# Rebalancing the transpose work between engines, moving output stores to the ScalarE queue, and reordering the per-batch pipeline

A Trainium2 kernel in raw Bass, reviewed for correctness before it was run.

## The reference

~~~python
import numpy as np
import jax
import jax.numpy as jnp
def _softmax(x, axis=-1):
    return jax.nn.softmax(x, axis=axis)
def _gelu(x):
    return jax.nn.gelu(x, approximate=True)
def _silu(x):
    return jax.nn.silu(x)
def _sigmoid(x):
    return jax.nn.sigmoid(x)
def _layernorm(x, axis=-1, eps=1e-05):
    m = jnp.mean(x, axis=axis, keepdims=True)
    v = jnp.var(x, axis=axis, keepdims=True)
    return (x - m) / jnp.sqrt(v + eps)
def _scatter_add(tgt, idx, src, axis=0):
    return tgt.at[idx].add(src)
def _segment_sum(src, seg, n):
    return jax.ops.segment_sum(src, seg, n)
kernel_name = 'mk_xattn_seq_d1_seqx_r4_fa4a87'
def setup_inputs(seed: int=0):
    np.random.seed(seed)
    _w = jnp.asarray
    def _rec_inputs():
        import jax
        import jax.numpy as jnp
        _rk = jax.random.key(seed)
        x = -0.000125 + 0.9999 * jax.random.normal(jax.random.fold_in(_rk, 1), (16, 128, 1024), jnp.float32)
        _lenS = 128 - jax.random.randint(jax.random.fold_in(_rk, 7), (16,), 0, max(1, 128 // 4) + 1, jnp.int32)
        _lenS2 = 128 - jax.random.randint(jax.random.fold_in(_rk, 8), (16,), 0, max(1, 128 // 4) + 1, jnp.int32)
        _ctx_4096P = jax.random.normal(jax.random.fold_in(_rk, 11), (16, 16, 1024), jnp.float32)
        _ctx_4096c = jax.random.dirichlet(jax.random.fold_in(_rk, 511), 0.3 * jnp.ones((16,), jnp.float32), (16, 128))
        _ctx_4096t = jnp.einsum('bsk,bkd->bsd', _ctx_4096c, _ctx_4096P)
        _ctx_4096t = _ctx_4096t * jax.lax.rsqrt(jnp.mean(jnp.square(_ctx_4096t)) + 1e-12) * 0.953939
        ctx_4096 = -1.52775e-05 + 0.999936 * (_ctx_4096t + 0.3 * jax.random.normal(jax.random.fold_in(_rk, 611), (16, 128, 1024), jnp.float32))
        return (x, ctx_4096)
    x, ctx_4096 = _rec_inputs()
    def _L0_xattn_setup():
        import jax, jax.numpy as jnp
        import numpy as np
        B, C, N, H = (16, 128, 1024, 8)
        key = jax.random.key(seed)
        ks = jax.random.split(key, 10)
        s = 0.02
        return {'rgb_emb': jax.random.normal(ks[0], (B, C, N), jnp.float32), 'geo_emb': jax.random.normal(ks[1], (B, C, N), jnp.float32), 'wq_rgb': jax.random.normal(ks[2], (C, C), jnp.float32) * s, 'wk_rgb': jax.random.normal(ks[3], (C, C), jnp.float32) * s, 'wv_rgb': jax.random.normal(ks[4], (C, C), jnp.float32) * s, 'wq_point': jax.random.normal(ks[5], (C, C), jnp.float32) * s, 'wk_point': jax.random.normal(ks[6], (C, C), jnp.float32) * s, 'wv_point': jax.random.normal(ks[7], (C, C), jnp.float32) * s, 'proj_r2p': jax.random.normal(ks[8], (C, C), jnp.float32) * s, 'proj_p2r': jax.random.normal(ks[9], (C, C), jnp.float32) * s}
    _L0_xattn_all = _L0_xattn_setup()
    _L0_xattn_in = {k: v for k, v in _L0_xattn_all.items() if k in ('wq_rgb', 'wk_rgb', 'wv_rgb', 'wq_point', 'wk_point', 'wv_point', 'proj_r2p', 'proj_p2r')}
    del _L0_xattn_all
    return {'x': x, 'ctx_4096': ctx_4096, 'L0_xattn_wq_rgb': _L0_xattn_in['wq_rgb'], 'L0_xattn_wk_rgb': _L0_xattn_in['wk_rgb'], 'L0_xattn_wv_rgb': _L0_xattn_in['wv_rgb'], 'L0_xattn_wq_point': _L0_xattn_in['wq_point'], 'L0_xattn_wk_point': _L0_xattn_in['wk_point'], 'L0_xattn_wv_point': _L0_xattn_in['wv_point'], 'L0_xattn_proj_r2p': _L0_xattn_in['proj_r2p'], 'L0_xattn_proj_p2r': _L0_xattn_in['proj_p2r']}
def reference(x, ctx_4096, L0_xattn_wq_rgb, L0_xattn_wk_rgb, L0_xattn_wv_rgb, L0_xattn_wq_point, L0_xattn_wk_point, L0_xattn_wv_point, L0_xattn_proj_r2p, L0_xattn_proj_p2r):
    import jax
    import jax.numpy as jnp
    def _L0_xattn_ref(rgb_emb, geo_emb, wq_rgb, wk_rgb, wv_rgb, wq_point, wk_point, wv_point, proj_r2p, proj_p2r):
        import jax, jax.numpy as jnp
        import numpy as np
        B, C, N, H = (16, 128, 1024, 8)
        rgb = jnp.transpose(rgb_emb, (0, 2, 1))
        geo = jnp.transpose(geo_emb, (0, 2, 1))
        b, n, c = rgb.shape
        d = c // H
        scale = d ** (-0.5)
        def heads(x, w):
            return (x @ w.T).reshape(b, n, H, d).transpose(0, 2, 1, 3)
        def xca(q, k, v):
            attn = jax.nn.softmax(jnp.einsum('bhni,bhnj->bhij', q, k) * scale, axis=-1)
            out = jnp.einsum('bhnd,bhde->bhne', v, attn)
            return out.transpose(0, 2, 1, 3).reshape(b, n, c)
        res_p2r = xca(heads(rgb, wq_rgb), heads(geo, wk_point), heads(geo, wv_point)) @ proj_p2r.T
        res_r2p = xca(heads(geo, wq_point), heads(rgb, wk_rgb), heads(rgb, wv_rgb)) @ proj_r2p.T
        rgb_att = jnp.transpose(rgb + res_p2r, (0, 2, 1))
        geo_att = jnp.transpose(geo + res_r2p, (0, 2, 1))
        return rgb_att + geo_att
    x = _L0_xattn_ref(x, ctx_4096, L0_xattn_wq_rgb, L0_xattn_wk_rgb, L0_xattn_wv_rgb, L0_xattn_wq_point, L0_xattn_wk_point, L0_xattn_wv_point, L0_xattn_proj_r2p, L0_xattn_proj_p2r)
    return x
_drawn_inputs = setup_inputs
def setup_inputs(seed=0):
    import zlib
    import numpy as np
    out = dict(_drawn_inputs(seed))
    spreads = {}
    factors = {'L0_xattn_wq_rgb': 8.0,
     'L0_xattn_wk_rgb': 8.0,
     'L0_xattn_wv_rgb': 5.733,
     'L0_xattn_wq_point': 8.0,
     'L0_xattn_wk_point': 8.0,
     'L0_xattn_wv_point': 6.041,
     'L0_xattn_proj_r2p': 5.559,
     'L0_xattn_proj_p2r': 5.836}
    for name, (base, spread) in spreads.items():
        noise = np.random.default_rng([zlib.crc32(name.encode()), seed]).standard_normal(out[name].shape)
        drawn = base * np.exp(spread * noise) if base else spread * noise
        out[name] = jnp.asarray(drawn.astype(out[name].dtype))
    for name, factor in factors.items():
        out[name] = (out[name] * factor).astype(out[name].dtype)
    return out
~~~

## The kernel before

This version passed the check below.

~~~python
from contextlib import ExitStack
import concourse.bass as bass
from concourse import mybir
F32 = mybir.dt.float32
F32R = mybir.dt.float32r
ALU = mybir.AluOpType
ACT = mybir.ActivationFunctionType
P = 128
HEADS = 8
TILE = 128
BANK = 512
QUAD = 32
RAW_SLOTS = 6
SPLIT_SLOTS = 3
OUT_SLOTS = 4
PAIRS = 2
OFF_HEAD = -3.0e38
WARM = 42
WQR, WKR, WKP, WQP, PP, PR, WVP, WVR = range(8)
VECTOR_PAIRS = ((4, 5), (7, 8), (10, 11), (13, 14))
def bass_cross_channel_attention(nc: bass.Bass, x, ctx, weights, out):
    B, C, N = x.shape
    D = C // HEADS
    SCALE = float(D) ** -0.5
    HALF = N // 2
    TILES = N // TILE
    QUADS = P // QUAD
    on_vector = [b for pair in VECTOR_PAIRS for b in pair]
    on_tensor = [b for b in range(B) if b not in on_vector]
    assert C == P and HALF == BANK and B == 16 and on_tensor[0] == 0
    with ExitStack() as stack:
        def sb(name, shape, dt=F32):
            return stack.enter_context(nc.sbuf_tensor(name, shape, dt))
        def psum(name, shape):
            return stack.enter_context(nc.psum_tensor(name, shape, F32))
        def sem(name):
            return stack.enter_context(nc.semaphore(name))
        xz = sb("xz", [P, PAIRS, 2, N])
        gz = sb("gz", [P, PAIRS, 2, N])
        xt = sb("xt", [P, 2, N])
        gt = sb("gt", [P, 2, N])
        x_raw = sb("x_raw", [P, RAW_SLOTS, N])
        g_raw = sb("g_raw", [P, RAW_SLOTS, N])
        x_hi = sb("x_hi", [P, SPLIT_SLOTS, N], F32R)
        x_lo = sb("x_lo", [P, SPLIT_SLOTS, N], F32R)
        g_hi = sb("g_hi", [P, SPLIT_SLOTS, N], F32R)
        g_lo = sb("g_lo", [P, SPLIT_SLOTS, N], F32R)
        out_sb = sb("out_sb", [P, OUT_SLOTS, N])
        gram_hi = sb("gram_hi", [P, P], F32R)
        gram_lo = sb("gram_lo", [P, P], F32R)
        uv = sb("uv", [P, 2, P])
        scores = sb("scores", [P, 2, P])
        min_neg = sb("min_neg", [P, 2])
        expd = sb("expd", [P, 2, P])
        row_sum = sb("row_sum", [P, 2])
        row_inv = sb("row_inv", [P, 2])
        probs = sb("probs", [P, 2, P])
        y_sb = sb("y_sb", [P, 2, P])
        t_hi = sb("t_hi", [P, 2, 2, P], F32R)
        t_lo = sb("t_lo", [P, 2, 2, P], F32R)
        w_sb = sb("w_sb", [P, 8, P])
        wu_hi = sb("wu_hi", [P, 2, P], F32R)
        wu_lo = sb("wu_lo", [P, 2, P], F32R)
        warm = sb("warm", [P, P], mybir.dt.bfloat16)
        ident2 = sb("ident2", [P, 2, P])
        head_mask = sb("head_mask", [P, P])
        out_ps = psum("out_ps", [P, N])
        xt_ps = psum("xt_ps", [P, BANK])
        gt_ps = psum("gt_ps", [P, BANK])
        gram_bank = psum("gram_bank", [P, BANK])
        uv_bank = psum("uv_bank", [P, BANK])
        sy_bank = psum("sy_bank", [P, BANK])
        t_bank = psum("t_bank", [P, BANK])
        gram_ps = gram_bank[:, 0:P]
        uv_ps = uv_bank[:, 0:2 * P]
        s_ps = sy_bank[:, 0:2 * P]
        y_ps = sy_bank[:, 2 * P:4 * P]
        t_ps = t_bank[:, 0:2 * P]
        x_first = sem("x_first")
        g_first = sem("g_first")
        xz_loaded = [sem(f"xz_loaded{s}") for s in range(PAIRS)]
        gz_loaded = [sem(f"gz_loaded{s}") for s in range(PAIRS)]
        x_loaded = [sem(f"x_loaded{s}") for s in range(RAW_SLOTS)]
        g_loaded = [sem(f"g_loaded{s}") for s in range(RAW_SLOTS)]
        out_stored = [sem(f"out_stored{s}") for s in range(OUT_SLOTS)]
        last_stored = [sem(f"last_stored{half}") for half in range(2)]
        w_loaded = sem("w_loaded")
        wu_loaded = sem("wu_loaded")
        warm_ready = sem("warm_ready")
        wu_hi_ready = sem("wu_hi_ready")
        wu_lo_ready = sem("wu_lo_ready")
        ident_ready = sem("ident_ready")
        mask_ready = sem("mask_ready")
        xt_done = sem("xt_done")
        gt_done = sem("gt_done")
        xt_copied = sem("xt_copied")
        xt_turned = sem("xt_turned")
        gt_ready = sem("gt_ready")
        gram_done = sem("gram_done")
        gram_hi_ready = sem("gram_hi_ready")
        gram_lo_ready = sem("gram_lo_ready")
        uv_done = sem("uv_done")
        uv_copied = sem("uv_copied")
        s_done = sem("s_done")
        s_masked = sem("s_masked")
        exp_done = sem("exp_done")
        inv_done = sem("inv_done")
        probs_ready = sem("probs_ready")
        y_done = sem("y_done")
        y_copied = sem("y_copied")
        t_done = sem("t_done")
        t_summed = sem("t_summed")
        t_hi_ready = sem("t_hi_ready")
        t_lo_ready = sem("t_lo_ready")
        x_hi_ready = sem("x_hi_ready")
        g_hi_ready = sem("g_hi_ready")
        x_lo_ready = sem("x_lo_ready")
        g_lo_ready = sem("g_lo_ready")
        half_done = sem("half_done")
        half_copied = sem("half_copied")
        x_turn = x.rearrange("b (a k) (q m) -> q k (b a) m", a=QUADS, q=QUADS)
        g_turn = ctx.rearrange("b (a k) (q m) -> q k (b a) m", a=QUADS, q=QUADS)
        def load_turned(eng, src, dst, loaded, pair, quads):
            first = VECTOR_PAIRS[pair][0]
            for q in quads:
                into = dst[q * QUAD:(q + 1) * QUAD, pair % PAIRS, :, :]
                eng.dma_start(into.rearrange("p e (a m) -> p (e a) m", a=QUADS),
                              src[q][:, QUADS * first:QUADS * (first + 2), :]).then_inc(loaded[pair % PAIRS], 16)
        def pair_turned(eng, pair):
            eng.wait_ge(xt_turned, 4 * pair + 4)
            eng.wait_ge(gt_ready, 2 * VECTOR_PAIRS[pair][1] + 2)
        def x_turned_half(eng, b, half):
            if b in on_vector:
                eng.wait_ge(xt_turned, 2 * on_vector.index(b) + 1 + half)
            else:
                eng.wait_ge(xt_copied, 2 * on_tensor.index(b) + 1 + half)
        def plain_loaded(eng, b, loaded):
            eng.wait_ge(loaded[b % RAW_SLOTS], 16 * (b // RAW_SLOTS) + 16)
        block = stack.enter_context(nc.Block())
        @block.gpsimd
        def _(pool):
            nc.gpsimd.memset(ident2[:, :, :], 0.0).then_inc(ident_ready, 1)
            pool.wait_ge(ident_ready, 1)
            nc.gpsimd.affine_select(out=ident2[:, :, :], in_=ident2[:, :, :], compare_op=ALU.not_equal, fill=1.0,
                                    base=0, pattern=[[0, 2], [-1, P]], channel_multiplier=1).then_inc(ident_ready, 1)
            nc.gpsimd.memset(head_mask[:, :], 0.0).then_inc(mask_ready, 1)
            pool.wait_ge(mask_ready, 1)
            mask = head_mask[:, :].rearrange("p (h d) -> p h d", h=HEADS)
            nc.gpsimd.affine_select(out=mask, in_=mask, compare_op=ALU.is_ge, fill=OFF_HEAD, base=0,
                                    pattern=[[-D, HEADS], [0, D]], channel_multiplier=1).then_inc(mask_ready, 1)
            pool.wait_ge(mask_ready, 2)
            nc.gpsimd.affine_select(out=mask, in_=mask, compare_op=ALU.is_ge, fill=OFF_HEAD, base=D - 1,
                                    pattern=[[D, HEADS], [0, D]], channel_multiplier=-1).then_inc(mask_ready, 1)
            for b in range(B):
                raw_slot, slot = b % RAW_SLOTS, b % SPLIT_SLOTS
                if b >= SPLIT_SLOTS:
                    pool.wait_ge(half_done, 2 * (b - SPLIT_SLOTS) + 2)
                pool.wait_ge(x_hi_ready, b + 1)
                nc.gpsimd.tensor_tensor(x_lo[:, slot, :], x_raw[:, raw_slot, :], x_hi[:, slot, :].bitcast(F32),
                                        ALU.subtract).then_inc(x_lo_ready, 1)
                pool.wait_ge(g_hi_ready, b + 1)
                nc.gpsimd.tensor_tensor(g_lo[:, slot, :], g_raw[:, raw_slot, :], g_hi[:, slot, :].bitcast(F32),
                                        ALU.subtract).then_inc(g_lo_ready, 1)
        @block.sync
        def _(sp):
            def load_plain(b):
                slot = b % RAW_SLOTS
                sp.dma_start(x_raw[:, slot, :], x[b]).then_inc(x_loaded[slot], 16)
                sp.dma_start(g_raw[:, slot, :], ctx[b]).then_inc(g_loaded[slot], 16)
            def store(b):
                sp.wait_ge(half_copied, 2 * b + 2)
                sp.dma_start(out[b], out_sb[:, b % OUT_SLOTS, :]).then_inc(out_stored[b % OUT_SLOTS], 16)
            first, second = slice(0, HALF), slice(HALF, N)
            sp.dma_start(x_raw[:, 0, first], x[0][:, first]).then_inc(x_first, 16)
            sp.dma_start(g_raw[:, 0, first], ctx[0][:, first]).then_inc(g_first, 16)
            sp.dma_start(x_raw[:, 0, second], x[0][:, second]).then_inc(x_loaded[0], 16)
            sp.dma_start(g_raw[:, 0, second], ctx[0][:, second]).then_inc(g_loaded[0], 16)
            load_plain(1)
            sp.dma_start(w_sb[:, WQR:WKR + 1, :], weights[:, WQR:WKR + 1, :]).then_inc(wu_loaded, 16)
            load_plain(2)
            sp.dma_start(w_sb[:, WKP:, :], weights[:, WKP:, :]).then_inc(w_loaded, 16)
            load_plain(3)
            load_turned(sp, x_turn, xz, xz_loaded, 0, (0, 2, 1, 3))
            load_turned(sp, g_turn, gz, gz_loaded, 0, (0, 2, 1, 3))
            load_plain(4)
            load_turned(sp, x_turn, xz, xz_loaded, 1, (0, 1))
            load_turned(sp, g_turn, gz, gz_loaded, 1, (0, 1))
            load_plain(5)
            for i in range(3, B + 3):
                for pair in range(PAIRS, len(VECTOR_PAIRS)):
                    if i == VECTOR_PAIRS[pair - PAIRS][1] + 1:
                        pair_turned(sp, pair - PAIRS)
                        load_turned(sp, x_turn, xz, xz_loaded, pair, (0, 1))
                        load_turned(sp, g_turn, gz, gz_loaded, pair, (0, 1))
                if i + 3 < B:
                    sp.wait_ge(x_lo_ready, i - 2)
                    sp.wait_ge(g_lo_ready, i - 2)
                    load_plain(i + 3)
                if i >= 4:
                    store(i - 4)
            for half in range(2):
                sp.wait_ge(half_copied, 2 * B - 1 + half)
                cols = slice(half * HALF, (half + 1) * HALF)
                sp.dma_start(out[B - 1][:, cols], out_sb[:, (B - 1) % OUT_SLOTS, cols]).then_inc(last_stored[half], 16)
            for s in range(OUT_SLOTS):
                sp.wait_ge(out_stored[s], 16 * len(range(s, B - 1, OUT_SLOTS)))
            for half in range(2):
                sp.wait_ge(last_stored[half], 16)
        @block.tensor
        def _(pe):
            def turn(b, half, raw, first_loaded, loaded, ps, done):
                if b == 0 and half == 0:
                    pe.wait_ge(first_loaded, 16)
                else:
                    plain_loaded(pe, b, loaded)
                for t in range(TILES // 2):
                    cols = slice(half * HALF + t * TILE, half * HALF + (t + 1) * TILE)
                    last = nc.tensor.transpose(ps[:, t * TILE:(t + 1) * TILE], raw[:, b % RAW_SLOTS, cols],
                                               ident2[:, 0, :])
                last.then_inc(done, 1)
            def turn_half(b, half):
                n = on_tensor.index(b)
                if n or half:
                    pe.wait_ge(xt_copied, 2 * n + half)
                turn(b, half, x_raw, x_first, x_loaded, xt_ps, xt_done)
                if n or half:
                    pe.wait_ge(gt_ready, 2 * b + 1 if half else 2 * on_tensor[n - 1] + 2)
                turn(b, half, g_raw, g_first, g_loaded, gt_ps, gt_done)
            def gram_half(b, half):
                x_turned_half(pe, b, half)
                pe.wait_ge(gt_ready, 2 * b + 1 + half)
                if half == 0 and b >= 1:
                    pe.wait_ge(gram_lo_ready, b)
                for t in range(half * TILES // 2, (half + 1) * TILES // 2):
                    cols = slice(t * TILE, (t + 1) * TILE)
                    last = nc.tensor.matmul(gram_ps, xt[:, b % 2, cols], gt[:, b % 2, cols], start=(t == 0),
                                            stop=(t == TILES - 1))
                if half == 1:
                    last.then_inc(gram_done, 1)
            def last_parts(b, half, first=0, end=6):
                slot = b % SPLIT_SLOTS
                cols = slice(half * HALF, (half + 1) * HALF)
                parts = [(t_hi, 0, x_hi), (t_hi, 1, g_hi), (t_hi, 0, x_lo), (t_hi, 1, g_lo), (t_lo, 0, x_hi), (t_lo, 1, g_hi)]
                if half == 0:
                    pe.wait_ge(t_hi_ready, b + 1)
                if first == 0 and b >= 1:
                    pe.wait_ge(half_copied, 2 * (b - 1) + 1 + half)
                for n in range(first, end):
                    w, which, moving = parts[n]
                    if half == 0 and n == 2:
                        pe.wait_ge(x_lo_ready, b + 1)
                        pe.wait_ge(g_lo_ready, b + 1)
                    if half == 0 and n == 4:
                        pe.wait_ge(t_lo_ready, b + 1)
                    last = nc.tensor.matmul(out_ps[:, cols], w[:, b % 2, which, :], moving[:, slot, cols], start=(n == 0),
                                            stop=(n == len(parts) - 1))
                if end == len(parts):
                    last.then_inc(half_done, 1)
            pe.wait_ge(warm_ready, 1)
            for _ in range(WARM):
                nc.tensor.matmul(out_ps[:, 0:P], warm[:, :], warm[:, :], start=True, stop=True)
            pe.wait_ge(ident_ready, 2)
            for i in range(B + 4):
                g, s, y, l = i - 1, i - 2, i - 3, i - 4
                if l >= 0:
                    if l != B - 2:
                        last_parts(l, 0)
                    if l < B - 3 or l == B - 1:
                        last_parts(l, 1)
                if 0 <= s < B:
                    pe.wait_ge(gram_lo_ready, s + 1)
                    if s == 0:
                        pe.wait_ge(wu_lo_ready, 1)
                    else:
                        pe.wait_ge(uv_copied, s)
                    nc.tensor.matmul(uv_ps, gram_hi[:, :], wu_hi[:, :, :], start=True, stop=False)
                    nc.tensor.matmul(uv_ps, gram_hi[:, :], wu_lo[:, :, :], start=False, stop=False)
                    nc.tensor.matmul(uv_ps, gram_lo[:, :], wu_hi[:, :, :], start=False, stop=True).then_inc(uv_done, 1)
                if i in on_tensor:
                    turn_half(i, 0)
                if 0 <= y < B:
                    if y >= 1:
                        pe.wait_ge(y_copied, y)
                    pe.wait_ge(probs_ready, y + 1)
                    for a, wv in enumerate((WVP, WVR)):
                        last = nc.tensor.matmul(y_ps[:, a * P:(a + 1) * P], probs[:, a, :], w_sb[:, wv, :],
                                                start=True, stop=True)
                    last.then_inc(y_done, 1)
                if i == B + 2:
                    last_parts(B - 2, 1, 0, 3)
                if 0 <= g < B:
                    gram_half(g, 0)
                if 0 <= y < B:
                    pe.wait_ge(y_copied, y + 1)
                    if y >= 1:
                        pe.wait_ge(t_lo_ready, y)
                    nc.tensor.matmul(t_ps[:, 0:P], y_sb[:, 1, :], w_sb[:, PR, :], start=True, stop=True)
                    nc.tensor.matmul(t_ps[:, P:2 * P], y_sb[:, 0, :], w_sb[:, PP, :], start=True,
                                     stop=True).then_inc(t_done, 1)
                if i == B + 2:
                    last_parts(B - 2, 1, 3, 6)
                if i in on_tensor:
                    turn_half(i, 1)
                if 0 <= g < B:
                    gram_half(g, 1)
                if 0 <= s < B:
                    pe.wait_ge(uv_copied, s + 1)
                    if s == 0:
                        pe.wait_ge(w_loaded, 16)
                    else:
                        pe.wait_ge(s_masked, 2 * s)
                    nc.tensor.matmul(s_ps[:, 0:P], uv[:, 0, :], w_sb[:, WKP, :], start=True, stop=True)
                    nc.tensor.matmul(s_ps[:, P:2 * P], w_sb[:, WQP, :], uv[:, 1, :], start=True,
                                     stop=True).then_inc(s_done, 1)
                if i == B + 1:
                    last_parts(B - 3, 1)
                    last_parts(B - 2, 0)
        @block.scalar
        def _(act):
            def split_hi(b, raw, loaded, hi, hi_ready):
                plain_loaded(act, b, loaded)
                if b == 0:
                    act.wait_ge(x_first, 16)
                    act.wait_ge(g_first, 16)
                if b >= SPLIT_SLOTS:
                    act.wait_ge(half_done, 2 * (b - SPLIT_SLOTS) + 2)
                nc.scalar.copy(hi[:, b % SPLIT_SLOTS, :], raw[:, b % RAW_SLOTS, :]).then_inc(hi_ready, 1)
            def evacuate(b, half):
                act.wait_ge(half_done, 2 * b + 1 + half)
                if half == 0 and b >= OUT_SLOTS:
                    act.wait_ge(out_stored[b % OUT_SLOTS], 16 * (b // OUT_SLOTS))
                cols = slice(half * HALF, (half + 1) * HALF)
                nc.scalar.copy(out_sb[:, b % OUT_SLOTS, cols], out_ps[:, cols]).then_inc(half_copied, 1)
            def copy_xt(b, half):
                act.wait_ge(xt_done, 2 * on_tensor.index(b) + 1 + half)
                if b >= 2:
                    act.wait_ge(gram_done, b - 1)
                nc.scalar.copy(xt[:, b % 2, half * HALF:(half + 1) * HALF], xt_ps[:, :]).then_inc(xt_copied, 1)
            issued_in = {3 if pair < PAIRS else VECTOR_PAIRS[pair - PAIRS][1] + 1: pair
                         for pair in range(1, len(VECTOR_PAIRS))}
            for i in range(B + 4):
                s, y, l = i - 2, i - 3, i - 4
                pair = issued_in.get(i)
                if 0 <= s < B:
                    act.wait_ge(gram_done, s + 1)
                    if s >= 1:
                        act.wait_ge(uv_done, s)
                    nc.scalar.copy(gram_hi[:, :], gram_ps).then_inc(gram_hi_ready, 1)
                if 0 <= y < B:
                    if y >= 1:
                        act.wait_ge(probs_ready, y)
                    for a in range(2):
                        act.wait_ge(s_masked, 2 * y + 1 + a)
                        nc.scalar.activation(expd[:, a, :], scores[:, a, :], ACT.Exp,
                                             bias=min_neg[:, a:a + 1], scale=-1.0,
                                             accum_out=row_sum[:, a:a + 1]).then_inc(exp_done, 1)
                if 0 <= s < B:
                    split_hi(s, x_raw, x_loaded, x_hi, x_hi_ready)
                if pair is not None:
                    if pair >= PAIRS:
                        pair_turned(act, pair - PAIRS)
                    load_turned(act, x_turn, xz, xz_loaded, pair, (2,))
                if l >= 0:
                    evacuate(l, 0)
                if pair is not None:
                    load_turned(act, g_turn, gz, gz_loaded, pair, (2,))
                if l >= 0 and l not in (B - 3, B - 2):
                    evacuate(l, 1)
                if 0 <= s < B:
                    act.wait_ge(uv_done, s + 1)
                    if s >= 1:
                        act.wait_ge(s_done, s)
                    nc.scalar.copy(uv[:, :, :], uv_ps.rearrange("p (a c) -> p a c", a=2)).then_inc(uv_copied, 1)
                if i in on_tensor:
                    copy_xt(i, 0)
                if pair is not None:
                    load_turned(act, x_turn, xz, xz_loaded, pair, (3,))
                if 0 <= s < B:
                    split_hi(s, g_raw, g_loaded, g_hi, g_hi_ready)
                if 0 <= y < B:
                    act.wait_ge(t_summed, y + 1)
                    if y >= 2:
                        act.wait_ge(half_done, 2 * y - 2)
                    nc.scalar.copy(t_hi[:, y % 2, :, :], t_ps.rearrange("p (a c) -> p a c", a=2)).then_inc(t_hi_ready, 1)
                if l in (B - 3, B - 2):
                    evacuate(l, 1)
                if i in on_tensor:
                    copy_xt(i, 1)
                if pair is not None:
                    load_turned(act, g_turn, gz, gz_loaded, pair, (3,))
                if i == 1:
                    act.wait_ge(wu_loaded, 16)
                    nc.scalar.copy(wu_hi[:, :, :], w_sb[:, WQR:WKR + 1, :]).then_inc(wu_hi_ready, 1)
        @block.vector
        def _(dve):
            def turn_half(b, half, src, loaded, dst, turned):
                n = on_vector.index(b)
                pair, at = n // 2, n % 2
                dve.wait_ge(loaded[pair % PAIRS], 64 * (pair // PAIRS) + 64)
                dve.wait_ge(gram_done, b - 1)
                blocks = src[:, pair % PAIRS, at, :].rearrange("p (a j i) -> p j a i", a=QUADS, i=QUAD)
                first = half * TILES // 2
                cols = slice(half * HALF, (half + 1) * HALF)
                nc.vector.transpose(dst[:, b % 2, cols].rearrange("p (j a k) -> p j a k", a=QUADS, k=QUAD),
                                    blocks[:, first:first + TILES // 2, :, :]).then_inc(turned, 1)
            def copy_gt(b, half):
                dve.wait_ge(gt_done, 2 * on_tensor.index(b) + 1 + half)
                if b >= 2:
                    dve.wait_ge(gram_done, b - 1)
                nc.vector.tensor_copy(gt[:, b % 2, half * HALF:(half + 1) * HALF], gt_ps[:, :]).then_inc(gt_ready, 1)
            nc.vector.memset(warm[:, :], 0.0).then_inc(warm_ready, 1)
            dve.wait_ge(ident_ready, 2)
            dve.wait_ge(mask_ready, 3)
            t_both = t_ps.rearrange("p (a c) -> p a c", a=2)
            for i in range(B + 3):
                g, y = i - 2, i - 3
                small_on = 0 <= y < B
                if small_on:
                    dve.wait_ge(s_done, y + 1)
                    for a in range(2):
                        nc.vector.tensor_tensor_reduce(out=scores[:, a, :], in0=s_ps[:, a * P:(a + 1) * P],
                                                       in1=head_mask[:, :], scale=-SCALE, scalar=3.0e38, op0=ALU.add,
                                                       op1=ALU.min, accum_out=min_neg[:, a:a + 1]).then_inc(s_masked, 1)
                if i == 2:
                    dve.wait_ge(wu_hi_ready, 1)
                    nc.vector.tensor_tensor(wu_lo[:, :, :], w_sb[:, WQR:WKR + 1, :], wu_hi[:, :, :].bitcast(F32),
                                            ALU.subtract).then_inc(wu_lo_ready, 1)
                if 0 <= g < B:
                    dve.wait_ge(gram_hi_ready, g + 1)
                    if g >= 1:
                        dve.wait_ge(uv_done, g)
                    nc.vector.tensor_tensor(gram_lo[:, :], gram_ps, gram_hi[:, :].bitcast(F32),
                                            ALU.subtract).then_inc(gram_lo_ready, 1)
                if i in on_vector:
                    turn_half(i, 0, xz, xz_loaded, xt, xt_turned)
                if small_on:
                    dve.wait_ge(exp_done, 2 * y + 2)
                    nc.vector.reciprocal(row_inv[:, :], row_sum[:, :]).then_inc(inv_done, 1)
                    dve.wait_ge(inv_done, y + 1)
                    if y >= 1:
                        dve.wait_ge(y_done, y)
                    nc.vector.tensor_tensor(probs[:, :, :], expd[:, :, :],
                                            row_inv[:, :].unsqueeze(2).to_broadcast([P, 2, P]),
                                            ALU.mult).then_inc(probs_ready, 1)
                if i in on_vector:
                    turn_half(i, 0, gz, gz_loaded, gt, gt_ready)
                    turn_half(i, 1, xz, xz_loaded, xt, xt_turned)
                if small_on:
                    dve.wait_ge(y_done, y + 1)
                    if y >= 1:
                        dve.wait_ge(t_done, y)
                    nc.vector.tensor_copy(y_sb[:, :, :], y_ps.rearrange("p (a c) -> p a c", a=2)).then_inc(y_copied, 1)
                if i in on_vector:
                    turn_half(i, 1, gz, gz_loaded, gt, gt_ready)
                if i in on_tensor:
                    copy_gt(i, 0)
                if small_on:
                    dve.wait_ge(t_done, y + 1)
                    nc.vector.tensor_tensor(t_both, t_both, ident2[:, :, :], ALU.add).then_inc(t_summed, 1)
                if i in on_tensor:
                    copy_gt(i, 1)
                if small_on:
                    dve.wait_ge(t_hi_ready, y + 1)
                    if y >= 2:
                        dve.wait_ge(half_done, 2 * y - 2)
                    nc.vector.tensor_tensor(t_lo[:, y % 2, :, :], t_both, t_hi[:, y % 2, :, :].bitcast(F32),
                                            ALU.subtract).then_inc(t_lo_ready, 1)
def kernel(**inputs):
    import numpy as _np
    import concourse.bacc as _bacc
    from concourse import mybir as _mybir
    from concourse.bass_utils import run_bass_kernel_spmd as _run
    w = {name[len("L0_xattn_"):]: _np.asarray(a) for name, a in inputs.items() if name.startswith("L0_xattn_")}
    packed = [w["wq_rgb"].T, w["wk_rgb"].T, w["wk_point"].T, w["wq_point"].T, w["proj_p2r"].T, w["proj_r2p"].T,
              w["wv_point"], w["wv_rgb"]]
    arrays = {
        "in_x_dram": _np.ascontiguousarray(inputs["x"]),
        "in_ctx_dram": _np.ascontiguousarray(inputs["ctx_4096"]),
        "in_weights_dram": _np.ascontiguousarray(_np.stack(packed, axis=1)),
    }
    nc = _bacc.Bacc("TRN2", target_bir_lowering=False, num_devices=1)
    args = [nc.dram_tensor(name, a.shape, _mybir.dt.from_np(a.dtype), kind="ExternalInput").ap()
            for name, a in arrays.items()]
    out = nc.dram_tensor("out_0_dram", arrays["in_x_dram"].shape, _mybir.dt.float32, kind="ExternalOutput").ap()
    bass_cross_channel_attention(nc, *args, out)
    r = _run(nc, [arrays], core_ids=[0])
    return r.results[0]["out_0_dram"]
~~~

## The change

The change moves two more batches to the VectorE transpose path, so that ten batches arrive pre-turned through `load_turned` and only six are transposed on TensorE. Output stores, and the first `ctx` load, move from the sync queue to the ScalarE queue, and the turned loads are spread over more trips. On trips that still transpose on TensorE, the second half of the transposes, the `y` product and the PSUM copies are reordered so that the engines wait less on each other.

~~~diff
--- before.py
+++ after.py
@@ -16,9 +16,9 @@
 PAIRS = 2
 OFF_HEAD = -3.0e38
 WARM = 42
 WQR, WKR, WKP, WQP, PP, PR, WVP, WVR = range(8)
-VECTOR_PAIRS = ((4, 5), (7, 8), (10, 11), (13, 14))
+VECTOR_PAIRS = ((5, 6), (7, 8), (10, 11), (12, 13), (14, 15))
 def bass_cross_channel_attention(nc: bass.Bass, x, ctx, weights, out):
     B, C, N = x.shape
     D = C // HEADS
     SCALE = float(D) ** -0.5
@@ -133,8 +133,9 @@
             if b in on_vector:
                 eng.wait_ge(xt_turned, 2 * on_vector.index(b) + 1 + half)
             else:
                 eng.wait_ge(xt_copied, 2 * on_tensor.index(b) + 1 + half)
+        first, second = slice(0, HALF), slice(HALF, N)
         def plain_loaded(eng, b, loaded):
             eng.wait_ge(loaded[b % RAW_SLOTS], 16 * (b // RAW_SLOTS) + 16)
         block = stack.enter_context(nc.Block())
         @block.gpsimd
@@ -166,28 +167,22 @@
             def load_plain(b):
                 slot = b % RAW_SLOTS
                 sp.dma_start(x_raw[:, slot, :], x[b]).then_inc(x_loaded[slot], 16)
                 sp.dma_start(g_raw[:, slot, :], ctx[b]).then_inc(g_loaded[slot], 16)
-            def store(b):
-                sp.wait_ge(half_copied, 2 * b + 2)
-                sp.dma_start(out[b], out_sb[:, b % OUT_SLOTS, :]).then_inc(out_stored[b % OUT_SLOTS], 16)
-            first, second = slice(0, HALF), slice(HALF, N)
             sp.dma_start(x_raw[:, 0, first], x[0][:, first]).then_inc(x_first, 16)
-            sp.dma_start(g_raw[:, 0, first], ctx[0][:, first]).then_inc(g_first, 16)
             sp.dma_start(x_raw[:, 0, second], x[0][:, second]).then_inc(x_loaded[0], 16)
-            sp.dma_start(g_raw[:, 0, second], ctx[0][:, second]).then_inc(g_loaded[0], 16)
             load_plain(1)
             sp.dma_start(w_sb[:, WQR:WKR + 1, :], weights[:, WQR:WKR + 1, :]).then_inc(wu_loaded, 16)
             load_plain(2)
             sp.dma_start(w_sb[:, WKP:, :], weights[:, WKP:, :]).then_inc(w_loaded, 16)
             load_plain(3)
-            load_turned(sp, x_turn, xz, xz_loaded, 0, (0, 2, 1, 3))
-            load_turned(sp, g_turn, gz, gz_loaded, 0, (0, 2, 1, 3))
             load_plain(4)
+            load_turned(sp, x_turn, xz, xz_loaded, 0, (0, 1))
+            load_turned(sp, g_turn, gz, gz_loaded, 0, (0, 1))
+            load_plain(5)
             load_turned(sp, x_turn, xz, xz_loaded, 1, (0, 1))
             load_turned(sp, g_turn, gz, gz_loaded, 1, (0, 1))
-            load_plain(5)
-            for i in range(3, B + 3):
+            for i in range(3, B):
                 for pair in range(PAIRS, len(VECTOR_PAIRS)):
                     if i == VECTOR_PAIRS[pair - PAIRS][1] + 1:
                         pair_turned(sp, pair - PAIRS)
                         load_turned(sp, x_turn, xz, xz_loaded, pair, (0, 1))
@@ -195,16 +190,10 @@
                 if i + 3 < B:
                     sp.wait_ge(x_lo_ready, i - 2)
                     sp.wait_ge(g_lo_ready, i - 2)
                     load_plain(i + 3)
-                if i >= 4:
-                    store(i - 4)
-            for half in range(2):
-                sp.wait_ge(half_copied, 2 * B - 1 + half)
-                cols = slice(half * HALF, (half + 1) * HALF)
-                sp.dma_start(out[B - 1][:, cols], out_sb[:, (B - 1) % OUT_SLOTS, cols]).then_inc(last_stored[half], 16)
-            for s in range(OUT_SLOTS):
-                sp.wait_ge(out_stored[s], 16 * len(range(s, B - 1, OUT_SLOTS)))
+            for slot in range(OUT_SLOTS):
+                sp.wait_ge(out_stored[slot], 16 * len(range(slot, B - 1, OUT_SLOTS)))
             for half in range(2):
                 sp.wait_ge(last_stored[half], 16)
         @block.tensor
         def _(pe):
@@ -255,8 +244,25 @@
                     last = nc.tensor.matmul(out_ps[:, cols], w[:, b % 2, which, :], moving[:, slot, cols], start=(n == 0),
                                             stop=(n == len(parts) - 1))
                 if end == len(parts):
                     last.then_inc(half_done, 1)
+            def uv_product(s):
+                pe.wait_ge(gram_lo_ready, s + 1)
+                if s == 0:
+                    pe.wait_ge(wu_lo_ready, 1)
+                else:
+                    pe.wait_ge(uv_copied, s)
+                nc.tensor.matmul(uv_ps, gram_hi[:, :], wu_hi[:, :, :], start=True, stop=False)
+                nc.tensor.matmul(uv_ps, gram_hi[:, :], wu_lo[:, :, :], start=False, stop=False)
+                nc.tensor.matmul(uv_ps, gram_lo[:, :], wu_hi[:, :, :], start=False, stop=True).then_inc(uv_done, 1)
+            def y_product(y):
+                if y >= 1:
+                    pe.wait_ge(y_copied, y)
+                pe.wait_ge(probs_ready, y + 1)
+                for a, wv in enumerate((WVP, WVR)):
+                    last = nc.tensor.matmul(y_ps[:, a * P:(a + 1) * P], probs[:, a, :], w_sb[:, wv, :],
+                                            start=True, stop=True)
+                last.then_inc(y_done, 1)
             pe.wait_ge(warm_ready, 1)
             for _ in range(WARM):
                 nc.tensor.matmul(out_ps[:, 0:P], warm[:, :], warm[:, :], start=True, stop=True)
             pe.wait_ge(ident_ready, 2)
@@ -266,31 +272,24 @@
                     if l != B - 2:
                         last_parts(l, 0)
                     if l < B - 3 or l == B - 1:
                         last_parts(l, 1)
-                if 0 <= s < B:
-                    pe.wait_ge(gram_lo_ready, s + 1)
-                    if s == 0:
-                        pe.wait_ge(wu_lo_ready, 1)
-                    else:
-                        pe.wait_ge(uv_copied, s)
-                    nc.tensor.matmul(uv_ps, gram_hi[:, :], wu_hi[:, :, :], start=True, stop=False)
-                    nc.tensor.matmul(uv_ps, gram_hi[:, :], wu_lo[:, :, :], start=False, stop=False)
-                    nc.tensor.matmul(uv_ps, gram_lo[:, :], wu_hi[:, :, :], start=False, stop=True).then_inc(uv_done, 1)
+                if 0 <= s < B and l >= 0:
+                    uv_product(s)
                 if i in on_tensor:
                     turn_half(i, 0)
-                if 0 <= y < B:
-                    if y >= 1:
-                        pe.wait_ge(y_copied, y)
-                    pe.wait_ge(probs_ready, y + 1)
-                    for a, wv in enumerate((WVP, WVR)):
-                        last = nc.tensor.matmul(y_ps[:, a * P:(a + 1) * P], probs[:, a, :], w_sb[:, wv, :],
-                                                start=True, stop=True)
-                    last.then_inc(y_done, 1)
+                if 0 <= s < B and l < 0:
+                    uv_product(s)
+                if 0 <= y < B and i not in on_tensor:
+                    y_product(y)
                 if i == B + 2:
                     last_parts(B - 2, 1, 0, 3)
                 if 0 <= g < B:
                     gram_half(g, 0)
+                if 0 <= y < B and i in on_tensor:
+                    y_product(y)
+                if i in on_tensor:
+                    turn_half(i, 1)
                 if 0 <= y < B:
                     pe.wait_ge(y_copied, y + 1)
                     if y >= 1:
                         pe.wait_ge(t_lo_ready, y)
@@ -298,10 +297,8 @@
                     nc.tensor.matmul(t_ps[:, P:2 * P], y_sb[:, 0, :], w_sb[:, PP, :], start=True,
                                      stop=True).then_inc(t_done, 1)
                 if i == B + 2:
                     last_parts(B - 2, 1, 3, 6)
-                if i in on_tensor:
-                    turn_half(i, 1)
                 if 0 <= g < B:
                     gram_half(g, 1)
                 if 0 <= s < B:
                     pe.wait_ge(uv_copied, s + 1)
@@ -330,18 +327,27 @@
                 if half == 0 and b >= OUT_SLOTS:
                     act.wait_ge(out_stored[b % OUT_SLOTS], 16 * (b // OUT_SLOTS))
                 cols = slice(half * HALF, (half + 1) * HALF)
                 nc.scalar.copy(out_sb[:, b % OUT_SLOTS, cols], out_ps[:, cols]).then_inc(half_copied, 1)
+            def store(b):
+                act.wait_ge(half_copied, 2 * b + 2)
+                nc.scalar.dma_start(out[b], out_sb[:, b % OUT_SLOTS, :]).then_inc(out_stored[b % OUT_SLOTS], 16)
+            def store_half(b, half):
+                act.wait_ge(half_copied, 2 * b + 1 + half)
+                cols = slice(half * HALF, (half + 1) * HALF)
+                nc.scalar.dma_start(out[b][:, cols], out_sb[:, b % OUT_SLOTS, cols]).then_inc(last_stored[half], 16)
             def copy_xt(b, half):
                 act.wait_ge(xt_done, 2 * on_tensor.index(b) + 1 + half)
                 if b >= 2:
                     act.wait_ge(gram_done, b - 1)
                 nc.scalar.copy(xt[:, b % 2, half * HALF:(half + 1) * HALF], xt_ps[:, :]).then_inc(xt_copied, 1)
-            issued_in = {3 if pair < PAIRS else VECTOR_PAIRS[pair - PAIRS][1] + 1: pair
-                         for pair in range(1, len(VECTOR_PAIRS))}
+            nc.scalar.dma_start(g_raw[:, 0, first], ctx[0][:, first]).then_inc(g_first, 16)
+            nc.scalar.dma_start(g_raw[:, 0, second], ctx[0][:, second]).then_inc(g_loaded[0], 16)
+            issued_in = {2 + 2 * pair if pair < PAIRS else VECTOR_PAIRS[pair - PAIRS][1] + 1: pair
+                         for pair in range(len(VECTOR_PAIRS))}
             for i in range(B + 4):
                 s, y, l = i - 2, i - 3, i - 4
-                pair = issued_in.get(i)
+                x_pair, g_pair = issued_in.get(i), issued_in.get(i - 1)
                 if 0 <= s < B:
                     act.wait_ge(gram_done, s + 1)
                     if s >= 1:
                         act.wait_ge(uv_done, s)
@@ -355,40 +361,47 @@
                                              bias=min_neg[:, a:a + 1], scale=-1.0,
                                              accum_out=row_sum[:, a:a + 1]).then_inc(exp_done, 1)
                 if 0 <= s < B:
                     split_hi(s, x_raw, x_loaded, x_hi, x_hi_ready)
-                if pair is not None:
-                    if pair >= PAIRS:
-                        pair_turned(act, pair - PAIRS)
-                    load_turned(act, x_turn, xz, xz_loaded, pair, (2,))
+                if x_pair is not None:
+                    if x_pair >= PAIRS:
+                        pair_turned(act, x_pair - PAIRS)
+                    load_turned(act, x_turn, xz, xz_loaded, x_pair, (2,))
+                if g_pair is not None:
+                    load_turned(act, g_turn, gz, gz_loaded, g_pair, (2,))
                 if l >= 0:
                     evacuate(l, 0)
-                if pair is not None:
-                    load_turned(act, g_turn, gz, gz_loaded, pair, (2,))
+                if l == B - 1:
+                    store_half(l, 0)
                 if l >= 0 and l not in (B - 3, B - 2):
                     evacuate(l, 1)
+                if l == B - 1:
+                    store_half(l, 1)
                 if 0 <= s < B:
                     act.wait_ge(uv_done, s + 1)
                     if s >= 1:
                         act.wait_ge(s_done, s)
                     nc.scalar.copy(uv[:, :, :], uv_ps.rearrange("p (a c) -> p a c", a=2)).then_inc(uv_copied, 1)
                 if i in on_tensor:
                     copy_xt(i, 0)
-                if pair is not None:
-                    load_turned(act, x_turn, xz, xz_loaded, pair, (3,))
                 if 0 <= s < B:
                     split_hi(s, g_raw, g_loaded, g_hi, g_hi_ready)
+                if 0 <= l < B - 3:
+                    store(l)
+                if x_pair is not None:
+                    load_turned(act, x_turn, xz, xz_loaded, x_pair, (3,))
+                if g_pair is not None:
+                    load_turned(act, g_turn, gz, gz_loaded, g_pair, (3,))
+                if i in on_tensor:
+                    copy_xt(i, 1)
                 if 0 <= y < B:
                     act.wait_ge(t_summed, y + 1)
                     if y >= 2:
                         act.wait_ge(half_done, 2 * y - 2)
                     nc.scalar.copy(t_hi[:, y % 2, :, :], t_ps.rearrange("p (a c) -> p a c", a=2)).then_inc(t_hi_ready, 1)
                 if l in (B - 3, B - 2):
                     evacuate(l, 1)
-                if i in on_tensor:
-                    copy_xt(i, 1)
-                if pair is not None:
-                    load_turned(act, g_turn, gz, gz_loaded, pair, (3,))
+                    store(l)
                 if i == 1:
                     act.wait_ge(wu_loaded, 16)
                     nc.scalar.copy(wu_hi[:, :, :], w_sb[:, WQR:WKR + 1, :]).then_inc(wu_hi_ready, 1)
         @block.vector
@@ -444,17 +457,17 @@
                                             ALU.mult).then_inc(probs_ready, 1)
                 if i in on_vector:
                     turn_half(i, 0, gz, gz_loaded, gt, gt_ready)
                     turn_half(i, 1, xz, xz_loaded, xt, xt_turned)
+                if i in on_tensor:
+                    copy_gt(i, 0)
                 if small_on:
                     dve.wait_ge(y_done, y + 1)
                     if y >= 1:
                         dve.wait_ge(t_done, y)
                     nc.vector.tensor_copy(y_sb[:, :, :], y_ps.rearrange("p (a c) -> p a c", a=2)).then_inc(y_copied, 1)
                 if i in on_vector:
                     turn_half(i, 1, gz, gz_loaded, gt, gt_ready)
-                if i in on_tensor:
-                    copy_gt(i, 0)
                 if small_on:
                     dve.wait_ge(t_done, y + 1)
                     nc.vector.tensor_tensor(t_both, t_both, ident2[:, :, :], ALU.add).then_inc(t_summed, 1)
                 if i in on_tensor:
~~~

## The check

The check is the build for the chip, then a run in the instruction-level simulator with its race detector on. The run must end, and the outputs must be finite and agree with the reference within bounds. The ways it can end:

A. it passes
B. a data race: two accesses to the same memory (SBUF, PSUM or DRAM) that nothing orders, a PSUM bank conflict among them
C. a semaphore race: a wait that different increments can meet, or an increment or clear that is not ordered with a wait and can change what the wait sees
D. deadlock or hang: instructions wait on each other for ever, whether the build finds the cycle, the simulator stops, or the run times out
E. NaN or inf turns up in an output or on the way
F. wrong values: finite, but they differ from the reference by more than the check allows
G. a read of memory that was never written or still holds another tile's data, or an access out of bounds
H. the build refuses the kernel: no space, an operand or instruction that the hardware rules do not allow, or a check of the builder such as low-precision accumulation
I. the chip stops the program with an error

## The review, before the run

The new sets are `on_vector` = 5,6,7,8,10,11,12,13,14,15 and `on_tensor` = 0,1,2,3,4,9.

**Deadlock in the reordered trips.** The trips with both a TensorE transpose and a `y` stage are i = 3, 4 and 9.
- On PE, `turn_half(i, 1)` now precedes the `t` matmuls. It needs `xt_copied` ≥ 2n+1 and `gt_ready` ≥ 2i+1.
- DVE runs `copy_gt(i, 0)` before it waits on `y_done`, so `gt_ready` does not depend on anything later in PE's trip.
- ACT runs `copy_xt(i, 0)` after the `uv` copy, which needs only `uv_done` from earlier in PE's trip.
- At i=3, PE does turn(3,0), uv(1), gram(2,0), y(0), turn(3,1), t(0). `probs_ready` ≥ 1 comes from the exps of ACT trip 3, which need only `s_done` ≥ 1 from PE trip 2.
- ACT's `copy_xt(i, 1)` precedes its `t_summed` wait, and PE issues turn(i,1) before t, so the orders agree.
- At i=9, n=5: `xt_copied` ≥ 10 and `gt_ready` ≥ 10 were both met in trip 4.
- At i=2 and 3, turn comes before uv. Its waits are met by copies of the previous trip.

**Turned buffers, the place that deserves the least trust.** There are five pairs over two slots, with loads issued from two queues.
- `issued_in` is {2:0, 4:1, 7:2, 9:3, 12:4}, with no key collision. The ctx part follows one trip later.
- DVE first needs the pairs at trips 5, 7, 10, 12 and 14, and every load is issued earlier.
- Each pair adds 4×16 = 64 to its semaphore: quads 0,1 from sync and 2,3 from ACT. Pair 4 waits for 64*2+64 = 192, which is the third use of slot 0.
- Reuse is gated on both queues by `pair_turned`. For pair 4 it needs `xt_turned` ≥ 12 and `gt_ready` ≥ 24, after DVE's trip 11. ACT's delayed ctx loads follow that wait in program order. A later pair's increments therefore cannot satisfy an earlier wait.
- The sync loop `range(3, B)` still reaches 7, 9 and 12, and the last plain load is also at 12.

**Stores on ACT.**
- `store(b)` waits `half_copied` ≥ 2b+2, after both evacuations were issued on the same engine. That covers 0..12 in the middle of the trip and 13, 14 after their deferred second half.
- `store_half` waits for 31 and 32.
- `out_stored` totals are 64, 64, 64 and 48, equal to the final waits.
- `evacuate` waits 16*(b//4) before it reuses an `out_sb` slot; for b=15 that is 48.

**First loads.** `g_first` and the second half of `ctx[0]` now come from ACT. PE and `split_hi` wait on both semaphores. `load_plain(6)` waits on `g_lo_ready`, so `g_loaded[0]` cannot reach 32 early.

**PSUM banks.**
- `sy_bank` holds both s and y. `y_product` waits `probs_ready`, which follows DVE's masked read. The s matmuls follow `pe.wait_ge(y_copied, y + 1)` in the same trip, so PE never writes while DVE reads.
- `t_bank`: PE waits `t_lo_ready` ≥ y, which follows ACT's read through `t_hi_ready`.
- `gt_ps` and `xt_ps` halves are gated by the copy counters. `gram_bank` is gated by `gram_lo_ready`, and `out_ps` by `half_copied`.
- Accumulation groups in one bank never interleave.

**SBUF.** Both `xt` and `gt` writers wait `gram_done` ≥ b-1 before reusing slot b%2, including where ACT and DVE alternate (batches 3/5, 4/6 and 7/9/11). `x_hi` is covered by the later `t_hi_ready` of the same engine.

**Tail.** (13,1) and (14,0) at PE trip 17 need `half_copied` 26 and 27, both issued before ACT's late evacuation. (14,1) needs 28, from the end of ACT trip 17.

**Build and numerics.** `first, second` are now closure variables. The inner functions that reuse `first` bind it locally. All pairs are consecutive batches, and the last slice ends at 64. The arithmetic and both transpose paths were already in use.

Chances: A 92, B 2, C 1, D 2, E 0.5, F 1, G 0.5, H 0.5, I 0.5.

Forecast: A.

## The result

The version passed the check. It also gave the right result on a Trainium2 chip.

## Which parts matter

Each of these was run through the same check:

- the change without its part at lines 170 to 206 (from `def store(b):`) of the kernel before: failed with a data race ("RaceCondition: Single-core race (core 0) / WRITE(g_raw) without proper synchronization with prior op WRITE(g_raw) that updates g_first to 16, but this WRITE only waited on g_first >= 0. Both are SDMA packets (numbered per (queue, engine) ring, over the whole run, in the order their producers registered them): prior is packets on HWDGE queue of Activation (qActDynamicHW) engines 0,1,2,3,4,5,6,7,8,9,10,11,12,13,14,15 (#0 on engine 0); current is packets on HWDGE queue of SP (qSPDynamicHW) engines 0,1,2,3,4,5,6,7,8,9,10,11,12,13,14,15 (#1 on engine 0): diff")
- the change without its part at lines 259 to 293 (from `pe.wait_ge(warm_ready, 1)`) of the kernel before: deadlocked ("DeadlockException: Deadlock detected! / simulate(): machine quiescent with 21 timeline(s) still parked — deadlock: /   core 0 I-1117: parked on SemWait { wait: SyncWait { sync_type: semaphore, id: 131, ant_name: Some("xt_done"), wait_mode: sem_ge_imm, wait_value: Some(2), wait_reg: None }, receive_overhead_ns: 8 }")

## Why

The version passed the check and gave the right result on a chip. The explanation below is read from the code, except where a run is named.

**Two halves of a move, shown by runs.**
- The first `ctx` loads moved from the sync queue to the ScalarE queue. With the sync part left out, both queues load `g_raw`. The run failed with "WRITE(g_raw) without proper synchronization with prior op WRITE(g_raw) that updates g_first to 16". In the full change only ACT writes that slot first. `load_plain(6)`, the next writer, sits behind `sp.wait_ge(g_lo_ready, i - 2)`, which is 1 at i=3.
- `turn_half(i, 1)` moved up on PE. Leaving out lines 259 to 293 removes its new place, while its old place lies past 293 and stays deleted.
- In code order, ACT in trip 0 reaches `copy_xt(0, 1)`, which waits `xt_done` ≥ 2, the parked wait in the message. PE issued only `turn_half(0, 0)` in trip 0. In trip 1 it stops in `turn_half(1, 0)` at `pe.wait_ge(xt_copied, 2 * n + half)`, which is 2, while ACT has given 1. Each waits for the other's next increment.

**The order inside trips 3, 4 and 9.** PE now runs `turn_half(i, 1)` before the `t` matmuls. That holds because the two copies it waits for do not need the same trip's `t`.
- ACT issues `copy_xt(i, 0)` before `act.wait_ge(t_summed, y + 1)`.
- DVE issues `copy_gt(i, 0)` before `dve.wait_ge(t_done, y + 1)`.
- Had either copy come after that wait, its engine would wait for `t` and PE would hold `t` behind the copy (not run).
- Moving `copy_gt(i, 0)` ahead of the `y_sb` copy is not needed for this, since PE issues `y_product` before `turn_half(i, 1)`.

**The bank shared by s and y.** In a trip PE writes `y_ps` only after `probs_ready`, which follows DVE's read of `s_ps`. From trip 3 on it writes `s_ps` after the earlier `pe.wait_ge(y_copied, y + 1)` that precedes `t`; in trip 2 nothing has been written to `y_ps` yet. With the s matmuls between `y_product` and that wait, PE could write the bank while DVE reads it (not run).

**Two slots for five pairs.** Each pair adds 64 to its slot's semaphore, from four DMAs on two queues. Pair 4 therefore waits for `64 * (pair // PAIRS) + 64` = 192. From pair 2 on, both queues pass `pair_turned` first. ACT's `ctx` loads come one trip later with no wait of their own. They are safe because the same stream passed that wait for `x_pair`. Placed a trip ahead of it, they could overwrite `gz` while DVE still reads it (not run).

`pair_turned` on ACT cannot close a cycle either. At trips 7, 9 and 12 it needs `gt_ready` 14, 18 and 24, which DVE gives in trips 6, 8 and 11 without waiting on anything that ACT issues after that wait.

**Stores on ACT.** `act.wait_ge(half_copied, 2 * b + 2)` keeps the DMA from reading `out_sb` before the copies complete. The stores number 4, 4, 4 and 3 per slot, matching the final 64, 64, 64 and 48, with batch 15 counted on `last_stored`.

**Not settled.** No run left out the ACT or DVE reorder, the new `VECTOR_PAIRS` or a single wait. The first run stopped at `g_raw`, so it says nothing about doubled stores. No run shows whether the kernel became faster.

## On a chip

The result states that this version gave the right answer on a Trainium2 chip, so the simulator's verdict on the output values is confirmed for that run; right values do not by themselves show that nothing races. What remains open is speed, for which nothing is shown. The absence of PSUM overlaps under other timing rests on the waits in the code; the Trainium skill, "PSUM — Partial Sum Buffer", says the hardware does not arbitrate such collisions.

## The review in hindsight

The forecast was right. The deciding step was the paired reading of the moved work: "DVE runs `copy_gt(i, 0)` before it waits on `y_done`" and "ACT runs `copy_xt(i, 0)` after the `uv` copy". Both show that PE's earlier `turn_half(i, 1)` waits on nothing that PE itself still holds back. The reading of the first loads, with `g_first` and the second half of `ctx[0]` now from ACT, covers the place where the run without the sync part raced.

Two gaps are real, though harmless. The full order was listed for i=3 only: for i=9 just the two entry waits were counted, and i=4, the first trip with both a last stage and a transpose, was not listed. The wait in `pair_turned`, which on ACT sits in the middle of compute, was used as proof of safe reuse. It was not checked explicitly for a cycle through DVE and PE.

## What to carry to other kernels

When an instruction moves to another place or another queue, check that the old issue is gone and the new one is present: the runs here gave a write-write race for a load issued on two queues and a deadlock for a transpose issued nowhere. When a producer is moved earlier in one engine's trip, list the semaphores it waits on and confirm that each engine raising them does so before it waits on anything the first engine now issues later. Where one semaphore counts DMAs from several queues, gate every queue on the buffer's reuse, because the Trainium skill, "DMA: Bandwidth & Descriptors", says that a later DMA's early increments can fill a shared count before an earlier DMA has fully landed.
